# A change to a kernel

A Trainium2 kernel in Tile for eight cores. Each change is traced through the code before it is run; then its result is given, and at the end why.

## The inputs

From the reference program:

~~~python
kernel_name = 'mk_xattn_seq_d2_seqx_r2_84c247'
~~~

The reference program's inputs, by name, type and shape, before any split over the cores:

~~~text
x: bfloat16 [8, 224, 512]
ctx_1024: bfloat16 [8, 750, 512]
L0_xattn_W_qkv: bfloat16 [1536, 512]
L0_xattn_b_qkv: bfloat16 [1536]
L0_xattn_W_o: bfloat16 [512, 512]
L0_xattn_b_o: bfloat16 [512]
L0_xattn_ln_gamma: bfloat16 [512]
L0_xattn_ln_beta: bfloat16 [512]
L1_xattn_Wq: bfloat16 [512, 512]
L1_xattn_bq: bfloat16 [512]
L1_xattn_Wk: bfloat16 [512, 512]
L1_xattn_bk: bfloat16 [512]
L1_xattn_Wv: bfloat16 [512, 512]
L1_xattn_bv: bfloat16 [512]
L1_xattn_Wo: bfloat16 [512, 512]
L1_xattn_bo: bfloat16 [512]
L1_xattn_gamma: bfloat16 [512]
L1_xattn_beta: bfloat16 [512]
~~~

## The kernel

This version passes the check below.

~~~python
import concourse.tile as tile
import concourse.bass as bass
from concourse import mybir
from concourse.libnrt import PhysicalAddress
from concourse.masks import make_identity
from concourse.replica_groups import get_dma_mask_from_physical, logical_to_physical_core_id
def input_shard_spec():
    a = ("core_a", "core_b", "hbm")
    return {"x": (a, None, None), "ctx_1024": (a, None, None)}
KVN = [128, 128, 128, 128, 128, 110]
HALVES = [(0, 128), (128, 96)]
GROUPS = [(0, 1, 4, 5), (2, 3, 6, 7), (8, 9, 12, 13), (10, 11, 14, 15)]
SCALE = 1.0 / (32.0 ** 0.5)
def kernel(tc, ins, outs):
    nc = tc.nc
    bf = mybir.dt.bfloat16
    f32 = mybir.dt.float32
    AF = mybir.ActivationFunctionType
    ALU = mybir.AluOpType
    out = outs[0]
    import contextlib
    with contextlib.ExitStack() as es:
        sb = es.enter_context(tc.tile_pool(name="sbp", bufs=1))
        wk = es.enter_context(tc.tile_pool(name="wkp", bufs=2))
        ps_s = es.enter_context(tc.tile_pool(name="ps_s", bufs=2, space=bass.MemoryType.PSUM))
        ps_a = es.enter_context(tc.tile_pool(name="ps_a", bufs=1, space=bass.MemoryType.PSUM))
        ps_c = es.enter_context(tc.tile_pool(name="ps_c", bufs=1, space=bass.MemoryType.PSUM))
        ps_m = es.enter_context(tc.tile_pool(name="ps_m", bufs=2, space=bass.MemoryType.PSUM))
        ident = sb.tile([128, 128], bf, name="ident")
        make_identity(nc, ident[:])
        mhalf = sb.tile([128, 1], f32, name="mhalf")
        nc.gpsimd.memset(mhalf[:], -0.5)
        ctx_n = sb.tile([128, 6, 512], bf, name="ctx_n")
        x_n = sb.tile([128, 2, 512], bf, name="x_n")
        cx = ins["ctx_1024"]
        qkv = ins["L0_xattn_W_qkv"]
        c5 = cx[0, 0:640, :].rearrange("(k p) d -> p k d", p=128)
        wkn = sb.tile([128, 2, 512], bf, name="wkn")
        wqn = sb.tile([128, 2, 512], bf, name="wqn")
        wk_src = qkv[512:1024, :].rearrange("(t p) i -> p t i", p=128)
        wq_src = qkv[0:512, :].rearrange("(t p) i -> p t i", p=128)
        nc.sync.dma_start(out=wkn[:, 0, :], in_=wk_src[:, 0, :])
        nc.sync.dma_start(out=ctx_n[:, 0:2, :], in_=c5[:, 0:2, :])
        nc.sync.dma_start(out=ctx_n[:, 2:4, :], in_=c5[:, 2:4, :])
        nc.sync.dma_start(out=wqn[:, 0, :], in_=wq_src[:, 0, :])
        nc.sync.dma_start(out=x_n[:, 0, :], in_=ins["x"][0, 0:128, :])
        nc.sync.dma_start(out=ctx_n[:, 4, :], in_=c5[:, 4, :])
        nc.sync.dma_start(out=ctx_n[:110, 5, :], in_=cx[0, 640:750, :])
        nc.sync.dma_start(out=wkn[:, 1, :], in_=wk_src[:, 1, :])
        nc.sync.dma_start(out=x_n[:96, 1, :], in_=ins["x"][0, 128:224, :])
        nc.sync.dma_start(out=wqn[:, 1, :], in_=wq_src[:, 1, :])
        biasA_n = sb.tile([12, 128], bf, name="biasA_n")
        biasB_n = sb.tile([20, 128], bf, name="biasB_n")
        def row(ap):
            return ap.rearrange("(t p) -> t p", p=128)
        nc.gpsimd.dma_start(out=biasA_n[:], in_=row(ins["L0_xattn_b_qkv"][:]))
        for i, nm in enumerate(["L1_xattn_bq", "L1_xattn_bk", "L0_xattn_ln_gamma", "L0_xattn_ln_beta", "L1_xattn_bv"]):
            nc.gpsimd.dma_start(out=biasB_n[4 * i:4 * i + 4, :], in_=row(ins[nm][:]))
        BQ = [0, 12]
        BK = [4, 16]
        G0, B0 = 20, 24
        BV = [8, 28]
        WT = {}
        def loadw(nm, ap):
            t = sb.tile([128, 4, 512], bf, name="wt_" + nm)
            nc.sync.dma_start_transpose(out=t[:], in_=ap)
            WT[nm] = t
        WT["k0"] = sb.tile([128, 4, 512], bf, name="wt_k0")
        WT["q0"] = sb.tile([128, 4, 512], bf, name="wt_q0")
        def bcast(nm, ap, eng=None):
            t = sb.tile([128, 512], bf, name=nm)
            (eng or nc.sync).dma_start(out=t[:], in_=ap.partition_broadcast(128))
            return t
        loadw("v0", qkv[1024:1536, :])
        nc.sync.dma_start_transpose(out=WT["k0"][:, :, 256:512], in_=qkv[768:1024, :])
        nc.sync.dma_start_transpose(out=WT["q0"][:, :, 256:512], in_=qkv[256:512, :])
        loadw("k1", ins["L1_xattn_Wk"][:, :])
        loadw("o0", ins["L0_xattn_W_o"][:, :])
        bob = [bcast("bob0", ins["L0_xattn_b_o"][:])]
        loadw("q1", ins["L1_xattn_Wq"][:, :])
        loadw("v1", ins["L1_xattn_Wv"][:, :])
        bob.append(bcast("bob1", ins["L1_xattn_bo"][:]))
        gb0 = bcast("gb0", ins["L0_xattn_ln_gamma"][:])
        bb0 = bcast("bb0", ins["L0_xattn_ln_beta"][:])
        loadw("o1", ins["L1_xattn_Wo"][:, :])
        gb1 = bcast("gb1", ins["L1_xattn_gamma"][:])
        bb1 = bcast("bb1", ins["L1_xattn_beta"][:])
        P = []
        for i in range(24):
            t = sb.tile([128, 2, 4, 128], bf, name=f"P{i}")
            if i >= 12:
                nc.gpsimd.memset(t[:, :, :, 96:128], 0.0)
            P.append(t)
        pcount = [0]
        ctxT = sb.tile([128, 4, 768], bf, name="ctxT")
        xT = sb.tile([128, 4, 224], bf, name="xT")
        x1T = sb.tile([128, 4, 224], bf, name="x1T")
        biasT = sb.tile([128, 32], f32, name="biasT")
        KT = [sb.tile([128, 4, 768], bf, name=f"KT{l}") for l in range(2)]
        QT = [sb.tile([128, 4, 224], bf, name=f"QT{l}") for l in range(2)]
        V = [sb.tile([128, 6, 16, 33], bf, name=f"V{l}") for l in range(2)]
        for l in range(2):
            nc.gpsimd.memset(KT[l][:, :, 750:768], 0.0)
            nc.gpsimd.memset(V[l][:, :, :, 32:33], 1.0)
        def T(dst_ps, src, n):
            nc.tensor.transpose(dst_ps, src, ident[:n, :n])
        TAGS = {"m": ps_m, "s": ps_s, "c": ps_c, "av": ps_a}
        def pro_ps(tag):
            return TAGS[tag].tile([128, 4, 128], bf, name="ptr", tag=tag)
        def evac(dst, src, eng):
            if eng == 0:
                nc.vector.tensor_copy(dst, src)
            else:
                nc.scalar.copy(dst, src)
        def tr_ctx(k, eng, tag):
            n = KVN[k]
            pt = pro_ps(tag)
            for j in range(4):
                T(pt[:, j, :n], ctx_n[:n, k, j * 128:(j + 1) * 128], n)
            evac(ctxT[:, :, k * 128:k * 128 + n], pt[:, :, :n], eng)
        def tr_x(hf, eng, tag):
            q0, qn = HALVES[hf]
            pt = pro_ps(tag)
            for j in range(4):
                T(pt[:, j, :qn], x_n[:qn, hf, j * 128:(j + 1) * 128], qn)
            evac(xT[:, :, q0:q0 + qn], pt[:, :, :qn], eng)
        def tr_w(nm, src, t, eng, tag):
            pt = pro_ps(tag)
            for j in range(4):
                T(pt[:, j, :], src[:, t, j * 128:(j + 1) * 128], 128)
            evac(WT[nm][:, :, t * 128:(t + 1) * 128], pt[:], eng)
        def tr_bias(src, n, off, tag="c"):
            pt = TAGS[tag].tile([128, 20], bf, name="ptb", tag=tag)
            T(pt[:, :n], src[:, :], n)
            nc.vector.tensor_copy(biasT[:, off:off + n], pt[:, :n])
        KC = [(0, 512), (512, 238)]
        KC = [(0, 512), (512, 238), (0, 256), (256, 256)]
        def kproj(l, t, c, act=False):
            c0, cn = KC[c]
            pk = ps_m.tile([128, 512], f32, name="pk", tag="m")
            for j in range(4):
                nc.tensor.matmul(pk[:, :cn], WT[f"k{l}"][:, j, t * 128:(t + 1) * 128],
                                 ctxT[:, j, c0:c0 + cn], start=(j == 0), stop=(j == 3))
            bias = biasT[:, BK[l] + t:BK[l] + t + 1]
            if act:
                nc.scalar.activation(KT[l][:, t, c0:c0 + cn], pk[:, :cn], AF.Identity, bias=bias)
            else:
                nc.vector.tensor_scalar(KT[l][:, t, c0:c0 + cn], pk[:, :cn], bias, None, op0=ALU.add)
        def vproj(l, k, act=False):
            n = KVN[k]
            pv = ps_m.tile([128, 16, 32], f32, name="pv", tag="m")
            for j in range(4):
                nc.tensor.matmul(pv[:n], ctxT[:, j, k * 128:k * 128 + n], WT[f"v{l}"][:, j, :],
                                 start=(j == 0), stop=(j == 3))
            if act:
                nc.scalar.copy(V[l][:n, k, :, 0:32], pv[:n])
            else:
                nc.vector.tensor_copy(V[l][:n, k, :, 0:32], pv[:n])
        def qproj0(t, q0=0, q1=224, tag="c"):
            pq = TAGS[tag].tile([128, 224], f32, name="pq", tag=tag)
            for j in range(4):
                nc.tensor.matmul(pq[:, :q1 - q0], WT["q0"][:, j, t * 128:(t + 1) * 128], xT[:, j, q0:q1],
                                 start=(j == 0), stop=(j == 3))
            nc.vector.tensor_scalar(QT[0][:, t, q0:q1], pq[:, :q1 - q0], biasT[:, BQ[0] + t:BQ[0] + t + 1], None, op0=ALU.add)
        def qproj1(hf):
            q0, qn = HALVES[hf]
            pq = ps_c.tile([128, 4, 128], f32, name="pq1", tag="c")
            for t in range(4):
                for j in range(4):
                    nc.tensor.matmul(pq[:, t, :qn], WT["q1"][:, j, t * 128:(t + 1) * 128],
                                     x1T[:, j, q0:q0 + qn], start=(j == 0), stop=(j == 3))
            nc.vector.tensor_tensor(QT[1][:, :, q0:q0 + qn], pq[:, :, :qn],
                                    biasT[:, BQ[1]:BQ[1] + 4].unsqueeze(2).to_broadcast([128, 4, qn]), op=ALU.add)
        dens = sb.tile([128, 2, 2, 2, 8], f32, name="dens")
        res = {}
        pows = {}
        xr = {}
        ctxT_o = {(l, hf): sb.tile([128, 4, 128], bf, name=f"co{l}{hf}") for l in range(2) for hf in range(2)}
        STEPS = [(l, hf, sg, kind) for l in range(2) for hf in range(2) for sg in range(2) for kind in (0, 2, 1)]
        loc = {}
        def scores(i, parts):
            l, hf, sg, kind = STEPS[i]
            q0, qn = HALVES[hf]
            ss = {p: ps_s.tile([128, 2, 4, 128], f32, name=f"s{p}", tag="s") for p in parts}
            pp = {p: P[(2 * i + p) % len(P)] for p in parts}
            if kind < 2:
                seq = [(2 * sg + kind, k, k) for k in range(4)]
            else:
                seq = [(2 * sg + r, 4 + e, 2 * r + e) for r in range(2) for e in range(2)]
            for t, k, slot in seq:
                for g in range(4):
                    p = g // 2
                    if p not in parts:
                        continue
                    nc.tensor.matmul(ss[p][:, g % 2, slot, :qn], KT[l][32 * g:32 * g + 32, t, k * 128:(k + 1) * 128],
                                     QT[l][32 * g:32 * g + 32, t, q0:q0 + qn], start=True, stop=True,
                                     tile_position=(32 * g, 0))
                    loc[l, hf, 4 * t + g, k] = (pp[p], g % 2, slot)
            for p in parts:
                nc.scalar.activation(pp[p][:, :, :, :qn], ss[p][:, :, :, :qn], AF.Exp, scale=SCALE)
        avt = {}
        KORD = [[0, 1, 2, 3, 4, 5], [4, 5, 0, 1, 2, 3]]
        def av_part(l, hf, t, first, last, tag="av"):
            if first:
                avt[l, hf] = TAGS[tag].tile([128, 8, 33], f32, name="av", tag=tag)
            av = avt[l, hf]
            for h in range(4 * t, 4 * t + 4):
                for i, k in enumerate(KORD[t % 2]):
                    p, b, slot = loc[l, hf, h, k]
                    n = KVN[k]
                    nc.tensor.matmul(av[:, h % 8, :], p[:n, b, slot, :], V[l][:n, k, h, :], start=(i == 0), stop=(i == 5))
            if last:
                q0, qn = HALVES[hf]
                a = 0 if t % 2 == 0 or not first else 4
                z = 4 * (t % 2) + 4
                d = dens[:qn, l, hf, t // 2, a:z]
                nc.vector.reciprocal(d, av[:qn, a:z, 32])
                cn = wk.tile([128, 8, 32], bf, name="cn", tag="cn")
                nc.vector.tensor_tensor(cn[:qn, a:z], av[:qn, a:z, 0:32], d.unsqueeze(2).to_broadcast([qn, z - a, 32]), op=ALU.mult)
                cnt[l, hf, t] = (cn, [(2 * (t // 2) + x, x) for x in range(a // 4, z // 4)])
        cnt = {}
        def tc_part(l, hf, t):
            q0, qn = HALVES[hf]
            cn, js = cnt[l, hf, t]
            pool, tag = (ps_m, "m") if l == 1 and hf == 1 else (ps_c, "c")
            pt = pool.tile([128, 2, 128], bf, name="ptc", tag=tag)
            cf = cn[:].rearrange("p h d -> p (h d)")
            for i, (j, x) in enumerate(js):
                T(pt[:, i, :qn], cf[:qn, x * 128:(x + 1) * 128], qn)
            j0, jn = js[0][0], len(js)
            nc.vector.tensor_tensor(ctxT_o[l, hf][:, j0:j0 + jn, :qn], pt[:, :jn, :qn],
                                    biasT[:, BV[l] + j0:BV[l] + j0 + jn].unsqueeze(2).to_broadcast([128, jn, qn]), op=ALU.add)
        pot = {}
        def po_part(l, hf, js):
            q0, qn = HALVES[hf]
            if (l, hf) not in pot:
                pot[l, hf] = ps_c.tile([128, 512], f32, name="po", tag="c")
                if (l, hf) == (1, 1):
                    for i, part in enumerate(xr[1, 1]):
                        nc.tensor.matmul(pot[l, hf][:qn], ident[:qn, :qn], part[:qn], start=(i == 0), stop=False)
            po = pot[l, hf]
            for j in js:
                nc.tensor.matmul(po[:qn], ctxT_o[l, hf][:, j, :qn], WT[f"o{l}"][:, j, :],
                                 start=(j == 0 and (l, hf) != (1, 1)), stop=(j == 3))
            if not js:
                return
            if js[-1] == 3:
                ln_part(l, hf)
        lnx = {}
        def ln_part(l, hf):
            q0, qn = HALVES[hf]
            po = pot[l, hf]
            if (l, hf) == (1, 1):
                y = po
            else:
                y = wk.tile([128, 512], f32, name="y", tag="y")
                nc.vector.tensor_tensor(y[:qn], po[:qn], xr[l, hf][:qn], op=ALU.add)
            st = wk.tile([128, 6], f32, name="st", tag="st")
            nc.vector.bn_stats(st[:qn], y[:qn])
            mv = wk.tile([128, 2], f32, name="mv", tag="mv")
            nc.vector.bn_aggr(mv[:qn], st[:qn])
            ve = wk.tile([128, 1], f32, name="ve", tag="ve")
            nc.vector.tensor_scalar_add(ve[:qn], mv[:qn, 1:2], 1e-5)
            rs = wk.tile([128, 1], f32, name="rs", tag="rs")
            pows[l, hf] = nc.gpsimd.tensor_tensor(rs[:qn], ve[:qn], mhalf[:qn], op=ALU.pow)
            if l == 0:
                xh = wk.tile([128, 512], bf, name="xh", tag="xh")
                nc.vector.tensor_scalar(xh[:qn], y[:qn], mv[:qn, 0:1], rs[:qn], op0=ALU.subtract, op1=ALU.mult)
                lnx[hf] = xh
            else:
                yo = sb.tile([128, 512], bf, name=f"yo{hf}")
                tt = wk.tile([128, 512], f32, name="tt", tag="tt")
                for c in (slice(0, 256), slice(256, 512)):
                    nc.vector.scalar_tensor_tensor(tt[:qn, c], y[:qn, c], mv[:qn, 0:1], gb1[:qn, c], op0=ALU.subtract, op1=ALU.mult)
                for c in (slice(0, 256), slice(256, 512)):
                    nc.vector.scalar_tensor_tensor(yo[:qn, c], tt[:qn, c], rs[:qn], bb1[:qn, c], op0=ALU.mult, op1=ALU.add)
                res[hf] = yo
        def tx_part(hf):
            q0, qn = HALVES[hf]
            xh = lnx[hf]
            pt = ps_m.tile([128, 4, 128], bf, name="ptx", tag="m")
            for j in range(4):
                T(pt[:, j, :qn], xh[:qn, j * 128:(j + 1) * 128], qn)
            for j in range(4):
                nc.vector.tensor_scalar(x1T[:, j, q0:q0 + qn], pt[:, j, :qn], biasT[:, G0 + j:G0 + j + 1],
                                        biasT[:, B0 + j:B0 + j + 1], op0=ALU.mult, op1=ALU.add)
            t = sb.tile([128, 512], f32, name=f"xr1_{hf}")
            nc.gpsimd.tensor_tensor(t[:qn], xh[:qn], gb0[:qn], op=ALU.mult)
            nc.gpsimd.tensor_tensor(t[:qn], t[:qn], bb0b[:qn], op=ALU.add)
            xr[1, hf] = t
            if hf == 1:
                hi = sb.tile([128, 512], bf, name="xhi")
                lo = sb.tile([128, 512], bf, name="xlo")
                nc.gpsimd.tensor_copy(hi[:qn], t[:qn])
                nc.gpsimd.tensor_tensor(lo[:qn], t[:qn], hi[:qn], op=ALU.subtract)
                xr[1, hf] = (hi, lo)
        warm = sb.tile([128, 128], bf, name="warm")
        nc.vector.memset(warm[:], 0.5)
        wps = ps_a.tile([128, 128], f32, name="wps", tag="av")
        for hf, (q0, qn) in enumerate(HALVES):
            t = sb.tile([128, 512], f32, name=f"xr0_{hf}")
            nc.gpsimd.tensor_tensor(t[:qn], x_n[:qn, hf, :], bob[0][:qn], op=ALU.add)
            xr[0, hf] = t
        bb0b = sb.tile([128, 512], f32, name="bb0b")
        nc.gpsimd.tensor_tensor(bb0b[:], bb0[:], bob[1][:], op=ALU.add)
        S = lambda i: scores(i, (0, 1))
        S0 = lambda i: scores(i, (0,))
        S1 = lambda i: scores(i, (1,))
        AV = lambda l, hf, t: av_part(l, hf, t, t % 2 == 0, t % 2 == 1)
        K, VV, Q, TC, PO, TX, Q1 = kproj, vproj, qproj0, tc_part, po_part, tx_part, qproj1
        ALL = [0, 1, 2, 3]
        with tc.manual_schedule(engines={mybir.EngineType.PE}):
            def W(n, tag="m"):
                for _ in range(n):
                    wt = TAGS[tag].tile([128, 512], f32, name="wt", tag=tag)
                    nc.tensor.matmul(wt[:], ident[:], ctxT[:, 0, 0:512], start=True, stop=True)
            for _ in range(18):
                nc.tensor.matmul(wps[:], warm[:], warm[:], start=True, stop=True)
            tr_w("k0", wkn, 0, 0, "m")
            tr_ctx(0, 1, "s")
            tr_ctx(1, 0, "s")
            tr_bias(biasA_n, 12, 0, "m")
            tr_ctx(2, 1, "c")
            tr_ctx(3, 0, "av")
            K(0, 0, 2)
            tr_w("q0", wqn, 0, 1, "m")
            tr_x(0, 0, "s")
            K(0, 0, 3, True)
            Q(0, 0, 128, "c")
            tr_ctx(4, 1, "av")
            tr_ctx(5, 0, "s")
            S(0)
            tr_w("k0", wkn, 1, 0, "av")
            K(0, 0, 1); tr_x(1, 0, "c"); K(0, 1, 1); tr_w("q0", wqn, 1, 0, "av"); Q(0, 128, 224, "m"); VV(0, 0, True); Q(1); K(0, 1, 0)
            S(1)
            tr_bias(biasB_n, 20, 12); VV(0, 1, True)
            S(2)
            K(0, 2, 0); Q(2); VV(0, 2, True)
            S(3)
            K(0, 2, 1); K(0, 3, 1); Q(3); VV(0, 3, True)
            S(4)
            K(0, 3, 0); VV(0, 4, True)
            S(5)
            VV(0, 5, True); K(1, 0, 0)
            S(6)
            AV(0, 0, 0); AV(0, 0, 1); K(1, 0, 1)
            S(7)
            AV(0, 0, 2); TC(0, 0, 1); AV(0, 0, 3); K(1, 1, 0); TC(0, 0, 3)
            S(8)
            K(1, 1, 1); PO(0, 0, ALL)
            S(9)
            AV(0, 1, 0); K(1, 2, 0, True); AV(0, 1, 1); K(1, 2, 1)
            S(10)
            TX(0); TC(0, 1, 1); K(1, 3, 0, True); Q1(0)
            S(11)
            AV(0, 1, 2); VV(1, 0, True)
            S(12)
            AV(0, 1, 3); VV(1, 1); TC(0, 1, 3); K(1, 3, 1)
            S(13)
            PO(0, 1, ALL); W(1)
            S(14)
            VV(1, 2); W(1)
            S(15)
            VV(1, 3); TX(1); W(1)
            S(16)
            VV(1, 4); Q1(1)
            S(17)
            VV(1, 5); AV(1, 0, 0)
            S0(18); AV(1, 0, 1); S1(18); W(1)
            S0(19); AV(1, 0, 2); S1(19); TC(1, 0, 1); W(1)
            S0(20); AV(1, 0, 3); S1(20); W(1)
            S0(21); TC(1, 0, 3); W(1); S1(21); PO(1, 0, ALL)
            S0(22); AV(1, 1, 0); S1(22); W(2)
            S0(23); AV(1, 1, 1); S1(23); av_part(1, 1, 2, True, True, "m"); PO(1, 1, []); TC(1, 1, 1)
            W(1, "s"); PO(1, 1, [0, 1])
            TC(1, 1, 2)
            av_part(1, 1, 3, True, True)
            PO(1, 1, [2])
            W(2, "s")
            TC(1, 1, 3)
            W(2, "s")
            PO(1, 1, [3])
        ev = [sb.tile([128, 7, 512], bf, name=f"ev{hf}") for hf in range(2)]
        EV = [ev[0][:], ev[1][:96]]
        with tc.collective(replica_groups=[list(range(8))], shared_outs=EV, sems=2) as cc:
            for sig in cc.barrier_signals:
                tc.add_manual_dep(sig, pows[1, 0].ins.name, mybir.DependencyInfo(mybir.DependencyClass.NoSync, mybir.DependencyReason.DATA), reason="late")
            for hf, (q0, qn) in enumerate(HALVES):
                recv = cc.sems[hf]
                for arm in tc.SwitchCoreId([mybir.EngineType.Pool, mybir.EngineType.SP], n=128):
                    rank = arm.logical % 8
                    base = arm.logical - rank
                    root = logical_to_physical_core_id(base, arm.node_id_4)
                    if rank:
                        pa = PhysicalAddress.from_phys(root, node_id=arm.node_id_4)
                        mask = get_dma_mask_from_physical(arm.pa.phys, root)
                        cc.remote_dma(ev[hf][:qn, rank - 1, :], res[hf][:qn], remote_sem=recv,
                                      pid=pa.pnc, routing_id=pa.rid, dma_engine_mask=mask)
                    else:
                        inc = sum(bin(get_dma_mask_from_physical(
                            logical_to_physical_core_id(base + r, arm.node_id_4), root)).count("1") for r in range(1, 8))
                        if hf == 0:
                            cc.wait_entry_barrier(synchronizes=EV)
                        cc.wait_inc(recv, inc, acquire=[EV[hf]])
                        nc.sync.dma_start(out=out[0, q0:q0 + qn, :], in_=res[hf][:qn])
                        nc.sync.dma_start(out=out[1:8, q0:q0 + qn, :].rearrange("b p f -> p b f"), in_=ev[hf][:qn])
~~~

## The check

Each version is built for the chip and then run in the instruction-level simulator with its race detector on. The run must end, and the outputs must be finite and agree with the reference within bounds. A version can fail by a data race, a semaphore race, a deadlock, NaN or inf, wrong values, a read of memory that it has not written, or a refusal by the build. The simulator fills memory that was never written with NaN and refuses most reads of bytes that still belong to an earlier tile. Tile gives a tile its slot at its first write; tiles of one tag take their slots in the order in which the code first writes them, while other ready work may be reordered; a deadlock over slots is found when the kernel is built. The race detector takes semaphore waits and drains, with what follows from them, as order. Queue order serves between TensorE's matmuls and transposes, except in the row-tile case below; on another engine it does not order a compute instruction's write after an earlier compute instruction's read, whatever the distance. It also counts as data races, when nothing orders them, two engines on one PSUM bank and 32-partition quadrant, reads included; two matmuls from different row tiles of one tiling mode into one bank and quadrant; and two Pool instructions in which different Q7 cores both read or both write the same 16 partitions, the cores being counted from each operand's start partition. A wait on an engine's compute instruction covers its earlier compute instructions. Most reads of SBUF or PSUM bytes last written under another tensor's name are refused, padding included.

## Change 1, to the kernel above

~~~diff
--- before.py
+++ after.py
@@ -314,6 +314,9 @@
                 for _ in range(n):
                     wt = TAGS[tag].tile([128, 512], f32, name="wt", tag=tag)
                     nc.tensor.matmul(wt[:], ident[:], ctxT[:, 0, 0:512], start=True, stop=True)
+            def H():
+                wt = ps_m.tile([128, 512], f32, name="wt", tag="m")
+                nc.tensor.matmul(wt[:, :256], ident[:], ctxT[:, 0, 0:256], start=True, stop=True)
             for _ in range(18):
                 nc.tensor.matmul(wps[:], warm[:], warm[:], start=True, stop=True)
             tr_w("k0", wkn, 0, 0, "m")
@@ -353,32 +356,29 @@
             S(10)
             TX(0); TC(0, 1, 1); K(1, 3, 0, True); Q1(0)
             S(11)
-            AV(0, 1, 2); VV(1, 0, True)
+            AV(0, 1, 2)
             S(12)
-            AV(0, 1, 3); VV(1, 1); TC(0, 1, 3); K(1, 3, 1)
+            VV(1, 0); AV(0, 1, 3)
             S(13)
-            PO(0, 1, ALL); W(1)
+            K(1, 3, 1); TC(0, 1, 3); VV(1, 1)
             S(14)
-            VV(1, 2); W(1)
+            PO(0, 1, ALL); VV(1, 2)
             S(15)
-            VV(1, 3); TX(1); W(1)
+            VV(1, 3)
             S(16)
-            VV(1, 4); Q1(1)
+            VV(1, 4); TX(1)
             S(17)
-            VV(1, 5); AV(1, 0, 0)
-            S0(18); AV(1, 0, 1); S1(18); W(1)
-            S0(19); AV(1, 0, 2); S1(19); TC(1, 0, 1); W(1)
-            S0(20); AV(1, 0, 3); S1(20); W(1)
-            S0(21); TC(1, 0, 3); W(1); S1(21); PO(1, 0, ALL)
-            S0(22); AV(1, 1, 0); S1(22); W(2)
+            AV(1, 0, 0); VV(1, 5); Q1(1)
+            S0(18); AV(1, 0, 1); S1(18); H()
+            S0(19); AV(1, 0, 2); S1(19); TC(1, 0, 1); H()
+            S0(20); AV(1, 0, 3); S1(20); H()
+            S0(21); H(); TC(1, 0, 3); S1(21); H()
+            S0(22); PO(1, 0, ALL); S1(22)
+            AV(1, 1, 0)
             S0(23); AV(1, 1, 1); S1(23); av_part(1, 1, 2, True, True, "m"); PO(1, 1, []); TC(1, 1, 1)
-            W(1, "s"); PO(1, 1, [0, 1])
-            TC(1, 1, 2)
             av_part(1, 1, 3, True, True)
-            PO(1, 1, [2])
-            W(2, "s")
-            TC(1, 1, 3)
-            W(2, "s")
+            PO(1, 1, [0, 1]); TC(1, 1, 2); W(1, "s"); TC(1, 1, 3); PO(1, 1, [2])
+            W(1, "s")
             PO(1, 1, [3])
         ev = [sb.tile([128, 7, 512], bf, name=f"ev{hf}") for hf in range(2)]
         EV = [ev[0][:], ev[1][:96]]
~~~

### Trace

1. The diff, hunk by hunk.
 - Hunk 1 adds `H()`: one tile `wt`, [128, 512] f32, tag "m" in `ps_m`, one matmul into columns 0:256 from `ident` and `ctxT[:, 0, 0:256]`.
 - Hunk 2, S(11) to S(17): moves `VV(1, 0..5)`, `AV(0, 1, 3)`, `TC(0, 1, 3)`, `K(1, 3, 1)`, `PO(0, 1, ALL)`, `TX(1)`, `Q1(1)` and `AV(1, 0, 0)`; `VV(1, 0)` loses act; three `W(1)` go. Tags "m", "av", "c"; buffers V[1], KT[1], x1T, QT[1].
 - Hunk 2, steps 18 to 22: `W` becomes `H()`, `PO(1, 0, ALL)` moves between S0(22) and S1(22), and `AV(1, 1, 0)` follows S1(22).
 - Hunk 2, tail: `av_part(1, 1, 3, ...)` moves up, `W(2, "s")` shrinks, and TC and PO of (1, 1) are regrouped.

2. `H()`. The output is 256 f32, 1 KiB in one bank; a matmul output may fill a 2 KiB bank. `ident` is bf16 and written at the start; `ctxT` columns 0:256 come from `tr_ctx(0)` and `tr_ctx(1)`, long before S1(18). Does an unread tile hold a "m" slot? The earlier `W` tiles are likewise unread, and their release depends only on the accessors there are, here one matmul. The next "m" user follows it on the same PE queue. No cycle.

3. P tiles, since the AV calls moved. `pp = P[(2 * i + p) % len(P)]` with 24 tiles means that step i+12 overwrites step i. Steps 6..11 are (0, 1), overwritten by 18..23. `AV(0, 1, 2)` uses steps 9 and 10 and stands after S(11). `AV(0, 1, 3)` uses 10 and 11 and stands after S(12), which writes P[0] and P[1] of step 0, already used up. `AV(1, 0, 3)` uses 16 and 17 and stands after S0(20), which writes P[16]; steps 16 and 17 are P[8]..P[11]. Each read precedes its overwrite in the code.

4. KT[1] and QT[1]. Which scores need `K(1, 3, 1)`? Step 16 is (1, 0, sg 1, kind 2): t = 2, 3 and k = 4, 5. The call stands after S(13), before it. Step 12 needs QT[1] for hf 0 from `Q1(0)` after S(10). Step 18 is the first for (1, 1); `Q1(1)` is on the line before S0(18), and `TX(1)`, which writes its x1T columns 128:224, is after S(16). `TX(1)` reads `lnx[1]`, set by `PO(0, 1, ALL)` after S(14). All produced first.

5. V[1]. Who writes it before its first read? The memset writes only `V[l][:, :, :, 32:33]`. Columns 0:32 come from `vproj`, which for one k does `nc.vector.tensor_copy(V[l][:n, k, :, 0:32], pv[:n])`. New order of calls: `VV(1, 0)` after S(12), `VV(1, 1)` after S(13), `VV(1, 2)` after S(14), `VV(1, 3)` after S(15), `VV(1, 4)` after S(16). Then comes `AV(1, 0, 0); VV(1, 5); Q1(1)`.
 What does `AV(1, 0, 0)` read? t = 0, heads 0..3, `KORD[0] = [0, 1, 2, 3, 4, 5]`.
 - First trip, h = 0, i = 0, k = 0: `V[1][:128, 0, 0, :]`, written.
 - Middle, h = 0, i = 3, k = 3: written.
 - Last of the head, i = 5, k = 5: n = 110, `V[1][:110, 5, 0, :]`, 33 columns. Column 32 holds 1.0 from the memset; columns 0:32 are written only by `VV(1, 5)`, the next call.
 The same holds for h = 1, 2 and 3.

6. Could the machinery turn this order round? The dependencies are tracked as the code issues instructions: at `AV(1, 0, 0)` no writer of those bytes exists, so there is no read-after-write edge. The later copy gets a write-after-read edge and is held until the AV matmuls have finished. The matmuls also start and complete in program order by the Trainium skill's TensorE page, and the projection matmuls of `VV(1, 5)` come after AV's. So the read precedes the write on every schedule. The before-version had `VV(1, 5); AV(1, 0, 0)`.

7. Do the bytes hold something from another source? `V1` has its own name in the bufs=1 pool `sbp`, and nothing else writes its columns 0:32 at k = 5. In the simulator the memory is NaN. The operand of the matmul is therefore 110 partitions × 32 columns never written, for each of four heads. If the read were let through, the products would land in `av[:, 0..3, 0:32]` and pass through the normalising multiply into `cn`, `ctxT_o[1, 0]` and the rows 0:128 of the output. No multiplication by zero hides it: the P slot is used over rows :110, holding exponentials.

8. Tail slots, for the remaining places. `av_part(1, 1, 3, True, True)` takes the "av" slot after the DVE reads of AV(1, 1, 1). Its `cn` is third in a two-slot tag and needs the `cn` of `TC(1, 1, 1)` released, whose transposes come earlier on PE. `ptc` of `TC(1, 1, 2)` needs the "m" slot of `av_part(1, 1, 2, ..., "m")`, read by DVE with no later PE work required. PO (1, 1) starts on its first identity matmul in the sole "c" bank, runs j = 0, 1, then 2, then 3, each after its TC. `po` of (1, 0) is released by the DVE add into y. No slot cycle shows.

9. Semaphores and the collective. `pows[1, 0]` is still set by `PO(1, 0, ALL)`, and the collective code is unchanged; nothing new there.

10. Weighing. One fault is certain on every schedule: `AV(1, 0, 0)` reads `V[1][:110, 5, 0:4, 0:32]` before `VV(1, 5)` writes it. It is ordered by the write-after-read edge, so it is not a race, and no cycle prevents the run from reaching it. The forecast is a read of memory never written.

Verdict before the run: it reads memory that it has not written, or goes out of bounds (chance of passing: 3 in 100).

### Result

The version read memory that it had not written, or went out of bounds.

~~~text
concourse.bass_interp.WorkerFailure: Worker process crashed during simulation: 1 (exit code 1), 2 (exit code 1), 3 (exit code 1), 4 (exit code 1), 5 (exit code 1), 6 (exit code 1), 7 (exit code 1), 8 (exit code 1)
Worker 1 raised RuntimeError: Attempt to read data for sbuf tensor V1_214 (id: 61) accessed memory that's partially uninitialized
(The other workers' errors are in this exception's `raised`, and on stderr.)
~~~

## Trying a fix

Step 5 found this fault. The message names the sbuf tensor V1_214, partially uninitialized: `AV(1, 0, 0)` reads `V[1][:110, 5, 0:4, 0:33]`, of which only column 32 is set, before `VV(1, 5)`. The repair has to put that call first, as the line had it before the change.

~~~diff
--- before.py
+++ after.py
@@ -369,5 +369,5 @@
             VV(1, 4); TX(1)
             S(17)
-            AV(1, 0, 0); VV(1, 5); Q1(1)
+            VV(1, 5); AV(1, 0, 0); Q1(1)
             S0(18); AV(1, 0, 1); S1(18); H()
             S0(19); AV(1, 0, 2); S1(19); TC(1, 0, 1); H()
~~~

With `VV(1, 5)` first, all six k chunks of V[1] are written before `AV(1, 0, 0)` reads any, and Tile makes the matmuls wait for the copy. The swap adds no tile: `pv` takes an "m" slot after `TX(1)`, whose `ptx` is read by DVE alone, and the "av" tile is unchanged. The remaining risk is a second fault in the regrouped tail, such as a slot deadlock, that the first one hid; the slots and P reuse recounted there show none. Chance of passing: 88 in 100.

The patched version passed the check.

The run confirms that `VV(1, 5)` before `AV(1, 0, 0)` cures the fault and that no second fault stood behind it; the patched version was not run on a chip. The patch gives up one part of the change, the AV-first order on that line. Putting `VV(1, 5)` on the line after S(16) should mend it too. The rest of the change passed together, and no run tested a part of it alone.

## Why change 1 failed

The deciding rule, that a version can fail by a read of memory that it has not written, is stated with the check. Tile takes dependencies from the order in which the code issues accesses, so it cannot supply a producer that comes later. What protected these lines before the change was the order of two calls alone. On a chip the output would be unreliable too (not run): the program reads whatever SBUF holds there and feeds it into the output rows of half 0.

The trace in hindsight. The forecast was right, by the real cause. Step 5 decided it by listing the `VV(1, k)` calls against `KORD[0]`; step 6 closed the escape that scheduling might reverse the two.

Step 1 slips where it lists `VV(1, 0..5)` as moved: `VV(1, 3)` and `VV(1, 4)` keep their places directly after S(15) and S(16). It also slips where it says that `W` becomes `H()` in steps 18 to 22: the `W(2)` of step 22 goes without a replacement, and step 21 has two `H()` for one `W(1)`. Nothing rested on either, since step 5 lists the `VV` calls in their true order and the fault lies in none of the `W` or `H()` tiles.

Step 8 found no slot cycle, and the patched version passing with the same tail bears that out.

To carry over. When calls in a hand-ordered schedule are moved, list for each moved reader every block its loop touches, the last index included, and find the earlier call that writes it; Tile cannot supply a producer that the code issues later.
